# A change to a kernel

A Trainium2 kernel in raw Bass. Each change is traced through the code before it is run; then its result is given, and at the end why.

## The inputs

From the reference program:

~~~python
kernel_name = 'mk_early_fusion_d1_tok_img768_r4_eb64e7'
~~~

The reference program's inputs, by name, type and shape:

~~~text
x: float32 [32, 3, 64, 64]
txt: float32 [32, 128, 192]
L0_tok_ln_gamma: float32 [3840]
L0_tok_ln_beta: float32 [3840]
L0_tok_W: float32 [3840, 192]
L0_tok_b: float32 [192]
L0_attn_W_Q: float32 [12, 192, 64]
L0_attn_W_K: float32 [12, 192, 64]
L0_attn_W_V: float32 [12, 192, 64]
L0_attn_W_O: float32 [768, 192]
L0_ffn_Wr: float32 [192, 8]
L0_ffn_w1: float32 [8, 192, 768]
L0_ffn_b1: float32 [8, 768]
L0_ffn_w2: float32 [8, 768, 192]
L0_ffn_b2: float32 [8, 192]
~~~

## The kernel

This version passes the check below. Parts that the changes do not touch are left out, as marked.

~~~python
from contextlib import ExitStack
import concourse.bass as bass
from concourse import mybir
F32 = mybir.dt.float32
F16 = mybir.dt.float16
BF16 = mybir.dt.bfloat16
I32 = mybir.dt.int32
U32 = mybir.dt.uint32
ALU = mybir.AluOpType
ACT = mybir.ActivationFunctionType
X = mybir.AxisListType.X
P = 128
EPS = 1e-5
D = 192
NI, IT, TT = 32, 16, 128
SEQ = IT + TT
TOK = NI * SEQ
H, DH = 12, 64
HD = H * DH
NE, FF = 8, 768
CAP = int(TOK / NE * 1.5)
WC, EC, TC, ROW = D, D + 2, D + 3, D + 4
XP = 18
WS = 64.0
QS = 8.0
RS = 1024.0
NPAIR_A = 2
NPAIR = NPAIR_A + NI // 2
UNITS = 8
KB = [[(0, 0, 128)], [(128, 0, 64), (0, 64, 64)], [(64, 0, 128)]]
BLK = [P] * (CAP // P) + ([CAP % P] if CAP % P else [])
NB = len(BLK)
FB = CAP // P
HALF = CAP // 2
def head_of(pos):
    g, r = divmod(pos, 3)
    return 6 * (g // 2) + g % 2 + 2 * r
def build(nc, x, txt, gam, bet, wemb, bemb, wq, wk, wv, wo, wr, w1, b1, w2, b2, out):
    himg_d = nc.dram_tensor("himg_d", (NI * IT, D), F32, kind="Internal").ap()
    vimg_d = nc.dram_tensor("vimg_d", (NI * IT, 2, HD), F16, kind="Internal").ap()
    xg_d = nc.dram_tensor("xg_d", (NE * CAP, ROW), I32, kind="Internal").ap()
    with ExitStack() as ctx:
        def sb(name, shape, dt, c=ctx):
            return c.enter_context(nc.sbuf_tensor(name, shape, dt))
        def sem(name):
            return ctx.enter_context(nc.semaphore(name))
        def ps(name, shape, dt):
            return ctx.enter_context(nc.psum_tensor(name, shape, dt))
        ident = sb("ident", [P, P], F16)
# ... lines 50 to 52 left out
        tri = sb("tri", [P, P], F16)
        ones = sb("ones", [P, P], F16)
        rowmask = sb("rowmask", [P, 8, P], F16)
# ... lines 56 to 72 left out
        ops = ps("ops", [P, 512], F32)
        po = ps("po", [P, 512], F32)
        poh = po[:, :].bitcast(F16)
# ... lines 76 to 123 left out
        def load192(eng, dst, src, s):
            n = 0
            for b, parts in enumerate(KB):
                for r, p0, k in parts:
                    eng.dma_start(dst(b, p0, k), src(r, k)).then_inc(s, 16)
                    n += 1
            return n
        SPLITS = [(0, 0), (1, 1), (2, 0), (3, 1)]
        LDW = [16 * 6, 16 * 12, 16 * 6, 16 * (12 + 4)]
        def split_hi(a, n, what, place):
            a.wait_ge(ld_w[n], LDW[n])
            if what < 3:
                a.activation(wqkvh[:, what, 0:HD], stage[:, place, 0:HD], ACT.Copy, scale=QS)
                a.activation(wqkvh[:, what, HD:3 * HD], stage[:, place, HD:3 * HD], ACT.Copy, scale=WS).then_inc(sp_hi, 1)
            else:
                a.activation(wrh[:, :, :], wr32[:, :, :], ACT.Copy, scale=RS)
                a.activation(woh[:, :, :], stage[:, place, 0:6 * D].rearrange("p (c n) -> p c n", n=D),
                             ACT.Copy, scale=WS).then_inc(sp_hi, 1)
        def split_lo(v, n, what, place):
            v.wait_ge(ld_w[n], LDW[n])
            v.wait_ge(sp_hi, n + 1)
            if what < 2:
                v.scalar_tensor_tensor(wqkvl[:, what, 0:HD], stage[:, place, 0:HD], QS, wqkvh[:, what, 0:HD],
                                       ALU.mult, ALU.subtract)
                v.scalar_tensor_tensor(wqkvl[:, what, HD:3 * HD], stage[:, place, HD:3 * HD], WS,
                                       wqkvh[:, what, HD:3 * HD], ALU.mult, ALU.subtract).then_inc(sp_lo, 1)
            elif what == 3:
                v.scalar_tensor_tensor(wrl[:, :, :], wr32[:, 0:2, :], RS, wrh[:, 0:2, :], ALU.mult, ALU.subtract)
                v.scalar_tensor_tensor(wol[:, :, :], stage[:, place, 0:6 * D].rearrange("p (c n) -> p c n", n=D), WS,
                                       woh[:, :, :], ALU.mult, ALU.subtract).then_inc(sp_lo, 1)
        def evac_t(eng, w, odd):
            for q in range(odd, 8, 2):
                n = min(8, 60 - 8 * q)
                eng.wait_ge(e_tp, 8 * w + q + 1)
                if w and q == odd:
                    eng.wait_ge(e_ps, w)
                dst = tte[:, 8 * q:8 * q + n, :]
                src = ptp[odd][:, 0:n * P].rearrange("p (n q) -> p n q", n=n)
                if odd:
                    eng.tensor_copy(dst, src).then_inc(e_td, 1)
                else:
                    eng.activation(dst, src, ACT.Copy).then_inc(e_ta, 1)
        OFF = [(1, 1), (1, 0), (1, 2), (0, 1), (2, 1)]
        with nc.Block() as block:
# ... lines 168 to 211 left out
            def _(g):
                g.memset(ident[:, :], 0.0).then_inc(c_set, 1)
                g.memset(identb[:, :], 0.0).then_inc(c_set, 1)
                g.memset(maskt[:, :, :], 0.0).then_inc(c_set, 1)
                g.memset(maski[:, :, :], 0.0).then_inc(c_set, 1)
                g.memset(tri[:, :], 1.0).then_inc(c_set, 1)
                g.memset(ones[:, :], 1.0).then_inc(c_set, 1)
                g.memset(rowmask[:, :, :], 1.0).then_inc(c_set, 1)
                g.memset(seli[:, :], 1.0).then_inc(c_set, 1)
                g.memset(zrow[:, :, :], 0).then_inc(c_set, 1)
# ... lines 222 to 237 left out
                g.iota(iota8[:, :], pattern=[[1, NE]], base=0, channel_multiplier=0,
                       allow_small_or_imprecise_dtypes=True).then_inc(c_set, 1)
                g.iota(zid, pattern=[[P, NB], [1, 1]], base=TOK, channel_multiplier=1).then_inc(c_set, 1)
                g.wait_ge(c_set, 21)
# ... lines 242 to 262 left out
                for w in range(4):
                    g.wait_ge(e_nx, w + 1)
                    g.wait_ge(e_hi, w + 1)
                    if w >= 2:
                        g.wait_ge(e_tp, 8 * (w - 1))
                    g.tensor_tensor(nxl[:, w % 2], nx[:, :, :, :].rearrange("p s r c -> p s (r c)"), nxh[:, w % 2], ALU.subtract).then_inc(e_lo, 1)
                g.wait_ge(pref, 16 * (2 * NE + 2))
            @block.scalar
            def _(a):
                for n, (what, place) in enumerate(SPLITS[:2]):
                    split_hi(a, n, what, place)
                for h in range(2):
                    a.wait_ge(e_wg, 2 + h)
                    a.activation(weh[:, 15 * h:15 * h + 15, :], wg[:, 15 * h:15 * h + 15, :], ACT.Copy).then_inc(e_wh, 1)
                for w in range(4):
                    a.wait_ge(e_nx, w + 1)
                    if w >= 2:
                        a.wait_ge(e_tp, 8 * (w - 1))
                    a.activation(nxh[:, w % 2], nx[:, :, :, :].rearrange("p s r c -> p s (r c)"), ACT.Copy).then_inc(e_hi, 1)
                    if w >= 1:
                        evac_t(a, w - 1, 0)
# ... lines 284 to 287 left out
            def _(v):
# ... lines 289 to 308 left out
                for h in range(2):
                    v.wait_ge(e_wh, h + 1)
                    v.tensor_tensor(wel[:, 15 * h:15 * h + 15, :], wg[:, 15 * h:15 * h + 15, :],
                                    weh[:, 15 * h:15 * h + 15, :], ALU.subtract).then_inc(e_wl, 1)
                v.wait_ge(e_beta, 1)
                v.tensor_tensor(cb[:, :], po[:, 0:D], bb[:, :], ALU.add).then_inc(ec, 1)
                v.wait_ge(e_beta, 2)
                v.tensor_copy(b1t[:, :], pj[0][:, 0:NE * 6])
                v.wait_ge(e_rs, 1)
                def window(w):
                    if w:
                        v.wait_ge(e_lo, w)
                        v.wait_ge(e_hi, w)
                    rows = pad[:, :, :, 16 * w:16 * w + 16].rearrange("p c r w -> p (c r) w")
                    shifted = bass.AP(tensor=rows.tensor, offset=rows.offset, ap=[rows.ap[0], [1, 3], rows.ap[1], rows.ap[2]])
                    v.tensor_scalar(nx[:, :, :, :], shifted, emv[:, w, 0:1], ers[:, w:w + 1],
                                    ALU.subtract, ALU.mult).then_inc(e_nx, 1)
                window(0)
                window(1)
                for w in range(4):
# ... lines 329 to 334 left out
                    v.wait_ge(ec, 13)
                    v.scalar_tensor_tensor(him[:, w, :], ops[:, 0:D], 1.0 / WS, cb[:, :], ALU.mult, ALU.add).then_inc(e_him, 1)
            @block.tensor
            def _(pe):
# ... lines 339 to 377 left out
        att = ExitStack()
# ... lines 379 to 383 left out
        xn = sb("xn", [P, 2, D], F32, att)
        x16 = sb("x16", [P, 2, 2, 2 * D], F16, att)
# ... lines 386 to 400 left out
        at = sb("at", [P, 2, 2, 6, P], F16, att)
# ... lines 402 to 412 left out
        sm = sb("sm", [P, 8], F32, att)
        pk = sb("pk", [P, 2, 2], F32, att)
        ix = sb("ix", [P, 2, 2], F32, att)
        oh = sb("oh", [P, 2, 2, NE], F32, att)
        ma = sb("ma", [P, 4, NE], F16, att)
        mb = sb("mb", [P, 4, NE], F16, att)
        c4 = sb("c4", [P, 4 * NE], F32, att)
        pos = sb("pos", [P, 2, NE], F32, att)
        ohp = sb("ohp", [P, 2, 2, NE], F32, att)
        pk2 = sb("pk2", [P, 2, 2], F32, att)
        sl = sb("sl", [P, 2, 2], F32, att)
        ov = sb("ov", [P, 2, 2], F32, att)
        sli = sb("sli", [P, 2, 2], I32, att)
# ... lines 426 to 431 left out
        mimg = sb("mimg", [P, 4, NE], F16, att)
        ipre = sb("ipre", [P, NI * NE], F32, att)
        cimg = sb("cimg", [P, 4, NE], F32, att)
# ... lines 435 to 447 left out
        S = {n: sem(n) for n in names}
        def isb(p):
            return not isinstance(p, int) or p >= NPAIR_A
        def wait(eng, name, v):
            if isinstance(v, int) and v <= 0:
                return
            eng.wait_ge(S[name], v)
            if eng is nc.sync and not isinstance(v, int):
                fixed(eng)
        def fixed(eng):
            eng.nop(nofuse=True)
        class Chain:
            def __init__(self, name):
                self.name, self.n = name, 0
            def done(self, ins):
                ins.then_inc(S[self.name], 1)
                self.n = self.n + 1
                return ins
            def here(self, eng):
                eng.wait_ge(S[self.name], self.n)
        SLOTS = 11
        LAG_T, LAG_V = 2, 3
        def unit(u):
            return u // 4, u % 4
        def step_pe(pe, s, par, pre, pro, attn, post, place):
# ... lines 473 to 493 left out
            def transpose_x(p):
                wait(pe, "x16r", p + 1)
                wait(pe, "pjl", 10 * pp + 9)
                for j in range(2):
                    for b in range(3):
                        mm = pe.transpose(pjh[0][:, (3 * j + b) * P:(3 * j + b + 1) * P],
                                          x16[:, apar, j, b * P:(b + 1) * P], ident[:, :])
                mm.then_inc(S["xtp"], 1)
            for k in range(SLOTS):
# ... lines 503 to 533 left out
                        pe.transpose(bank[:, r * P:(r + 1) * P], ph[:, u % 2, r, :], ident[:, :])
                        mm = pe.transpose(bank[:, (3 + r) * P:(4 + r) * P], pl[:, u % 2, r, :], ident[:, :])
                    if isb(pa):
                        mm = pe.transpose(bank[:, 6 * P:7 * P], pi[:, u % 2, :, :, :].rearrange("p r t c -> p (r t c)"),
                                          ident[:, :])
                    mm.then_inc(S["ptd"], 1)
                if post:
                    post_pe(pe, k, pq, 1 - apar)
                if attn and LAG_V <= k:
                    u = k - LAG_V
                    j, g = unit(u)
                    wait(pe, "ptv" if u % 2 else "pta", 4 * pa + u // 2 + 1)
                    if u % 2 == 0:
                        wait(pe, "ond", 4 * pa + u // 2)
                    if u == 0 and isb(pa):
                        wait(pe, "vil", 16 * 12 * (pa - 1))
                    z = u % 2 * 192
                    if isb(pa):
                        for w in range(2):
                            mm = pe.matmul(ops[:, z:z + 192], pt[:, u % 2, 6, :],
                                           vi[:, apar, j, w, g, :, :].rearrange("p r d -> p (r d)"), start=w == 0, stop=False)
# ... lines 555 to 561 left out
                                       stop=st or r == 2)
                    mm.then_inc(S["pvd"], 1)
        TERMS = [(0, 0, 0), (0, 1, 1), (0, 2, 2), (1, 0, 0), (1, 1, 1)]
        def post_pe(pe, k, p, par):
            if k < 4:
                j, z = divmod(k, 2)
                wait(pe, *(("cpd", p) if k == 0 else ("ate", 4 * p + k)))
                wait(pe, "asl", 4 * p + 2 * j + 2)
                for c in range(6):
                    mm = pe.transpose(poh[:, c * P:(c + 1) * P], a16[:, par, j, z, c * P:(c + 1) * P], ident[:, :])
                mm.then_inc(S["atp"], 1)
            if k == 4:
                wait(pe, "ate", 4 * p + 4)
                for j in range(2):
                    n = 0
                    for c in range(6):
                        for z, w in ((0, woh), (0, wol), (1, woh)):
                            mm = pe.matmul(po[:, j * D:(j + 1) * D], at[:, j, z, c, :], w[:, c, :], start=n == 0, stop=n == 17)
                            n += 1
                mm.then_inc(S["wod"], 1)
            if k == 7:
                wait(pe, "h1d", p + 1)
                wait(pe, "l2l", p + 1)
                for j in range(2):
                    for b in range(3):
                        mm = pe.transpose(poh[:, (3 * j + b) * P:(3 * j + b + 1) * P], x2_of(p)[:, j, b * P:(b + 1) * P], ident[:, :])
                mm.then_inc(S["x2p"], 1)
            if k == 8:
                wait(pe, "x2e", p + 1)
                for j in range(2):
                    for n, (w, b, e) in enumerate(TERMS):
                        mm = pe.matmul(po[:, j * NE:(j + 1) * NE], x2t[:, e, j * P:(j + 1) * P], (wrh, wrl)[w][:, b, :],
                                       start=n == 0, stop=n == 4)
                mm.then_inc(S["rtd"], 1)
            if k == 10:
                wait(pe, "mhd", p + 1)
                if isb(p):
                    pe.matmul(po[:, 0:32], tri[:, :], ma[:, :, :].rearrange("p a e -> p (a e)"), start=True, stop=False)
                    mm = pe.matmul(po[:, 0:32], ones[:, :], mb[:, :, :].rearrange("p a e -> p (a e)"), start=False, stop=True)
                elif p == 0:
                    mm = pe.matmul(po[:, 0:NE], ident[:, :], mimg[:, 0, :], start=True, stop=True)
                else:
                    im = mimg[:, :, :].rearrange("p t e -> p (t e)")
                    pe.matmul(po[:, 0:32], tri[:, :], im, start=True, stop=True)
                    for q in range(8):
                        mm = pe.matmul(po[:, 32 * (q + 1):32 * (q + 2)], rowmask[:, q, :], im, start=True, stop=True)
                mm.then_inc(S["cud"], 1)
        def step_dve(v, ch, s, par, pre, pro, attn, post, place):
            pp, pa, pq, pr = s, s - 1, s - 2, s - 3
            apar = 1 - par
            def norm(b):
                j, hb = divmod(b, 2)
                wait(v, "pvd", 8 * pa + 2 * b + 2)
                wait(v, "exd", 8 * pa + 2 * b + 2)
                wait(v, "asl", 4 * pa + b - 1)
                wait(v, "ond", 4 * pa + b)
                v.reciprocal(ri[:, :], rs[:, j, 2 * hb:2 * hb + 2, :].rearrange("p g r -> p (g r)")).then_inc(S["rid"], 1)
                wait(v, "rid", 4 * pa + b + 1)
                v.tensor_tensor(a32[:, b % 2, :, :], ops[:, 0:384].rearrange("p (h d) -> p h d", h=6),
                                ri[:, :].unsqueeze(2).broadcast_to((P, 6, DH)), ALU.mult).then_inc(S["ond"], 1)
            for k in range(SLOTS + 1):
                if attn and k < UNITS:
# ... lines 624 to 626 left out
                    v.tensor_reduce(nm[:, k % 2, :], sps[k % 2][:, 0:3 * SEQ].rearrange("p (r c) -> p r c", r=3)[:, :, lo:SEQ],
                                    X, ALU.max, negate=True).then_inc(S["mxd"], 1)
                if attn and 1 <= k <= UNITS:
                    u = k - 1
                    wait(v, "exd", 8 * pa + u + 1)
                    wait(v, "ptd", 8 * pa + u - 1)
                    v.tensor_copy(ph[:, u % 2, :, :], p32[:, u % 2, :, IT:SEQ]).then_inc(S["phd"], 1)
                    if isb(pa):
                        v.tensor_copy(pi[:, u % 2, 0:3, 0, :], p32[:, u % 2, :, 0:IT]).then_inc(S["phi"], 1)
                if attn and k >= 5 and k % 2 == 1:
                    norm((k - 5) // 2)
                if place and k == 0:
                    place_dve(v, ch, pr)
                if pro and k < 10:
                    n = k
                    wait(v, "pjh", 10 * pp + n + 1)
                    bank = pj[k % 2]
                    if k < 6:
                        v.scalar_tensor_tensor(qk[:, par, 1, n, :, :, IT:SEQ], bank[:, :].rearrange("p (t j c) -> p t j c", t=2, j=2),
                                               1.0 / WS, qk[:, par, 0, n, :, :, IT:SEQ], ALU.mult, ALU.subtract).then_inc(S["pjl"], 1)
                    else:
                        j, hf = divmod(k - 6, 2)
                        v.scalar_tensor_tensor(v16[:, par, j, 1, hf * 384:(hf + 1) * 384], bank[:, 0:384], 1.0 / WS,
                                               v16[:, par, j, 0, hf * 384:(hf + 1) * 384], ALU.mult, ALU.subtract).then_inc(S["pjl"], 1)
                if attn and LAG_T <= k < LAG_T + UNITS and k % 2 == 1:
                    u = k - LAG_T
# ... lines 653 to 661 left out
                    ch.here(v)
                    fixed(v)
                    for j in range(2):
                        v.bn_aggr(mv[:, j, :], bst[:, j, :]).then_inc(S["stat"], 1)
                if pre and k == 4:
                    scaled(v, hin[:, (par + 1) % 2], mv, rstd, xn, s + 1, "rst", "x16r", "xna")
                if post and k < SLOTS:
                    post_dve(v, ch, k, pq)
        def evac_pt(f, pa, u):
            n = 7 if isb(pa) else 6
            return f(pt[:, u % 2, 0:n, :], ptp[u % 2][:, 0:n * P].rearrange("p (n c) -> p n c", n=n))
        def post_dve(v, ch, k, p):
            B = isb(p)
            if k == 4:
                wait(v, "wod", p + 1)
                wait(v, "hres_ld", 16 * (p + 1))
                wait(v, "outd", 32 * p)
                wait(v, "l2n", 2 * p)
                v.scalar_tensor_tensor(h1[:, :, :], po[:, 0:2 * D].rearrange("p (j n) -> p j n", j=2), 1.0 / WS, hres[:, p_par(p), :, :],
                                       ALU.mult, ALU.add).then_inc(S["h1d"], 1)
                wait(v, "h1d", p + 1)
                for j in range(2):
                    ch.done(v.bn_stats(bst2[:, j, :], h1[:, j, :]))
                ch.here(v)
                fixed(v)
                for j in range(2):
                    v.bn_aggr(mv2[:, j, :], bst2[:, j, :]).then_inc(S["st2"], 1)
            if k == 5:
                scaled(v, h1, mv2, rstd2, xn2, p, "l2r", "l2l", "l2n")
            if k == 8:
                wait(v, "rtd", p + 1)
                wait(v, "erd", p)
                ch.done(v.tensor_scalar(lg[:, :, :], po[:, 0:2 * NE].rearrange("p (j e) -> p j e", j=2), 1.0 / RS, None, ALU.mult))
                ch.here(v)
                fixed(v)
                for j in range(2):
# ... lines 698 to 700 left out
                for j in range(2):
                    ch.done(v.max_index(mi[:, j, :], mx[:, j, :], lg[:, j, :]))
                v.tensor_tensor(dl[:, :, :], mx[:, :, :], mx[:, :, 0:1].broadcast_to((P, 2, 8)), ALU.subtract).then_inc(S["dld"], 1)
                ch.here(v)
                t0 = 2 * p if not B else None
# ... lines 706 to 712 left out
                if B:
                    wait(v, "cud", p)
                    ch.done(v.tensor_tensor(ma[:, 0:2, :], oht[:, :, 0, :], oht[:, :, 1, :], ALU.add))
                    ch.here(v)
                    ch.done(v.tensor_copy(mb[:, 1:3, :], ma[:, 0:1, :].broadcast_to((P, 2, NE))))
                    v.tensor_tensor(mb[:, 3, :], ma[:, 0, :], ma[:, 1, :], ALU.add).then_inc(S["mhd"], 1)
                    ch.here(v)
                else:
                    v.tensor_tensor(mimg[:, t0:t0 + 2, :], oht[:, :, 0, :], oht[:, :, 1, :], ALU.add).then_inc(S["mhd"], 1)
            if k == 9:
                wait(v, "erd", p + 1)
                ch.done(v.tensor_reduce(sm[:, 0:2], exr[:, :, :], X, ALU.add))
                ch.here(v)
                ch.done(v.reciprocal(sm[:, 2:4], sm[:, 0:2]))
                ch.here(v)
                ch.done(v.tensor_tensor(pk[:, :, :], exr[:, :, 0:2], sm[:, 2:4].unsqueeze(2).broadcast_to((P, 2, 2)), ALU.mult))
# ... lines 729 to 736 left out
                ch.done(v.tensor_tensor(r_[:, :, WC:WC + 2].bitcast(F32), pk[:, :, :], sm[:, 6:8].unsqueeze(2).broadcast_to((P, 2, 2)), ALU.mult))
                ch.done(v.tensor_copy(r_[:, :, EC].bitcast(F32), (ix[:, :, 0] if B else iximg[:, 2 * p:2 * p + 2, 0])))
                if B:
                    ch.done(v.tensor_copy(r_[:, :, TC], tid[:, :]))
                    ch.here(v)
                    ch.done(v.tensor_scalar(tid[:, :], tid[:, :], float(2 * SEQ), None, ALU.add))
            if k == 10:
                wait(v, "cud", p + 1)
                if B:
                    wait(v, "sld", p)
                    v.tensor_copy(c4[:, :], po[:, 0:32]).then_inc(S["cpd"], 1)
                elif p == 0:
                    v.tensor_copy(cimg[:, 0, :], po[:, 0:NE]).then_inc(S["cpd"], 1)
                else:
                    wait(v, "cpd", 1)
                    ch.done(v.tensor_copy(ipre[:, :].rearrange("p (t j e) -> p t j e", t=4, j=8),
                                          po[:, 32:288].rearrange("p (j t e) -> p t j e", j=8, t=4)))
                    ch.here(v)
                    v.tensor_copy(cimg[:, :, :], po[:, 0:32].rearrange("p (t e) -> p t e", t=4)).then_inc(S["cpd"], 1)
        def place_dve(v, ch, p):
            wait(v, "cpd", p + 1)
            if isb(p):
                b0 = 2 * (p - 2)
                cur = tb[:, bass.ds(b0 * NE, NE)].unsqueeze(1).broadcast_to((P, 2, NE))
                cc = c4[:, :].rearrange("p (a e) -> p a e", a=4)
                ch.done(v.tensor_tensor(pos[:, :, :], cc[:, 0:2, :], cur, ALU.add))
                ch.done(v.tensor_tensor(tb[:, bass.ds((b0 + 1) * NE, 2 * NE)].rearrange("p (a e) -> p a e", a=2), cc[:, 2:4, :], cur, ALU.add))
                ch.here(v)
                ch.done(v.tensor_tensor(pos[:, :, :], pos[:, :, :],
                                        ipre[:, bass.ds(b0 * NE, 2 * NE)].rearrange("p (a e) -> p a e", a=2), ALU.add))
                ch.here(v)
                slots(v, ch, ohp[:, :, :, :], oh[:, :, :, :], pos[:, :, :], pk2[:, :, :], sl[:, :, :], ov[:, :, :],
                      ix[:, :, :], sli[:, :, :], 2, "sld", p)
            elif p == 1:
                ip = ipre[:, :].rearrange("p (t j e) -> p t j e", t=4, j=8)
                for t in range(1, 4):
                    tot = ipre[:, (8 * t - 1) * NE:8 * t * NE]
                    ch.here(v)
                    ch.done(v.tensor_tensor(cimg[:, t, :], cimg[:, t, :], tot, ALU.add))
                    i = v.tensor_tensor(ip[:, t], ip[:, t], tot.unsqueeze(1).broadcast_to((P, 8, NE)), ALU.add)
                    if t < 3:
                        ch.done(i)
                    else:
                        i.then_inc(S["sld"], 2)
        def slots(v, ch, ohp_, oh_, pos_, pk_, sl_, ov_, ix_, sli_, n, name, p, also=lambda: None):
            ch.done(v.tensor_tensor(ohp_, oh_, pos_.unsqueeze(2).broadcast_to((P, n, 2, NE)), ALU.mult))
            ch.here(v)
            ch.done(v.tensor_reduce(pk_, ohp_, X, ALU.add))
            ch.here(v)
            ch.done(v.scalar_tensor_tensor(sl_, ix_, float(CAP), pk_, ALU.mult, ALU.add))
            ch.done(v.tensor_scalar(ov_, pk_, float(CAP), 65536.0, ALU.is_ge, ALU.mult))
            also()
            ch.here(v)
            if p is not None:
                wait(v, "dsp", 64 * (p - 2))
            v.tensor_tensor(sli_, sl_, ov_, ALU.add).then_inc(S[name], 1)
        def p_par(p):
            return PAR[0]
        PAR = [0]
        def step_act(a, s, par, pre, pro, attn, post, place):
            pp, pa, pq = s, s - 1, s - 2
            for k in range(SLOTS + 1):
# ... lines 799 to 809 left out
                if pre and k == 10:
                    wait(a, "xtp", s + 2)
                    a.activation(xt[:, 1 - par, :, :].rearrange("p b (j c) -> p j b c", j=2),
                                 pjh[0][:, 0:6 * P].rearrange("p (j b c) -> p j b c", j=2, b=3), ACT.Copy).then_inc(S["xte"], 1)
                if pro and k < 10:
                    n = k
# ... lines 816 to 824 left out
                    if k < 6:
                        a.activation(qk[:, par, 0, n, :, :, IT:SEQ], bank[:, :].rearrange("p (t j c) -> p t j c", t=2, j=2),
                                     ACT.Copy, scale=1.0 / WS).then_inc(S["pjh"], 1)
                    else:
                        j, hf = divmod(k - 6, 2)
                        a.activation(v16[:, par, j, 0, hf * 384:(hf + 1) * 384], bank[:, 0:384], ACT.Copy,
                                     scale=1.0 / WS).then_inc(S["pjh"], 1)
                if attn and LAG_T <= k < LAG_T + UNITS and k % 2 == 0:
                    u = k - LAG_T
                    wait(a, "ptd", 8 * pa + u + 1)
                    wait(a, "pvd", 8 * pa + u - 1)
                    evac_pt(lambda o, i: a.activation(o, i, ACT.Copy), pa, u).then_inc(S["pta"], 1)
                if attn and k >= 5 and k % 2 == 1:
                    b = (k - 5) // 2
                    j, hb = divmod(b, 2)
                    wait(a, "ond", 4 * pa + b + 1)
                    if b == 0:
                        wait(a, "atp", 4 * (pa - 1))
                    a.activation(a16[:, 1 - par, j, 0, hb * 384:(hb + 1) * 384].rearrange("p (h d) -> p h d", h=6),
                                 a32[:, b % 2, :, :], ACT.Copy).then_inc(S["ash"], 1)
                if pre and k == 5:
                    wait(a, "xna", 2 * (s + 1) + 2)
                    wait(a, "xtp", s)
                    a.activation(x16[:, 1 - par, :, 0:D], xn[:, :, :], ACT.Copy).then_inc(S["xnh"], 1)
                if post:
                    p = pq
                    if k == 5:
                        wait(a, "l2n", 2 * p + 2)
                        if isb(p):
                            wait(a, "dsp", 64 * (p - 3))
                        a.activation(x2_of(p)[:, :, 0:D], xn2[:, :, :], ACT.Copy).then_inc(S["l2h"], 1)
                    if k < 4:
                        j, z = divmod(k, 2)
                        wait(a, "atp", 4 * p + k + 1)
                        a.activation(at[:, j, z, :, :], poh[:, 0:6 * P].rearrange("p (c q) -> p c q", c=6), ACT.Copy).then_inc(S["ate"], 1)
                    if k == 7:
                        wait(a, "x2p", p + 1)
                        a.activation(x2t[:, :, :].rearrange("p b (j c) -> p j b c", j=2),
                                     poh[:, 0:6 * P].rearrange("p (j b c) -> p j b c", j=2, b=3), ACT.Copy).then_inc(S["x2e"], 1)
                    if k == 8:
                        wait(a, "dld", p + 1)
                        a.activation(exr[:, :, :], dl[:, :, :], ACT.Exp).then_inc(S["erd"], 1)
        def inv_std(g, c, rstd_, mv_, var, name, p):
            wait(g, var, 2 * p + 2)
            fixed(g)
            c.done(g.tensor_scalar(rstd_, mv_[:, :, 1], EPS, None, ALU.add))
            c.here(g)
            g.tensor_tensor(rstd_, rstd_, halfc[:, 0:2], ALU.pow).then_inc(S[name], 1)
        def scaled(v, h_, mv_, rstd_, xn_, p, inv, split, name):
            wait(v, inv, p + 1)
            wait(v, split, p)
            fixed(v)
            for j in range(2):
                v.tensor_scalar(xn_[:, j, :], h_[:, j, :], mv_[:, j, 0:1], rstd_[:, j:j + 1], ALU.subtract, ALU.mult).then_inc(S[name], 1)
        def x2_of(p):
            return (rows[:, PAR[0], :, 0:D] if isb(p) else rimg[:, 2 * p:2 * p + 2, 0:D]).bitcast(F16)
        def step_pool(g, c, s, par, pre, pro, attn, post, place):
            pp, pa, pq, pr = s, s - 1, s - 2, s - 3
            apar = 1 - par
            def split_a(b):
                j, hb = divmod(b, 2)
                wait(g, "ash", 4 * pa + b + 1)
                dst = [a16[:, apar, j, z, hb * 384:(hb + 1) * 384].rearrange("p (h d) -> p h d", h=6) for z in range(2)]
                g.tensor_tensor(dst[1], a32[:, b % 2, :, :], dst[0], ALU.subtract).then_inc(S["asl"], 1)
            for k in range(SLOTS + 1):
                if pro and isb(pp) and k == 0:
# ... lines 891 to 896 left out
                if attn and 1 <= k <= UNITS:
                    u = k - 1
                    wait(g, "phd", 8 * pa + u + 1)
                    if isb(pa):
                        wait(g, "phi", 8 * (pa - 2) + u + 1)
                        g.tensor_tensor(pi[:, u % 2, 0:3, 1, :], p32[:, u % 2, :, 0:IT], pi[:, u % 2, 0:3, 0, :], ALU.subtract).then_inc(S["pli"], 1)
                        wait(g, "pli", 8 * (pa - 2) + u + 1)
                    g.tensor_tensor(pl[:, u % 2, :, :], p32[:, u % 2, :, IT:SEQ], ph[:, u % 2, :, :], ALU.subtract).then_inc(S["pll"], 1)
                if place and isb(pr) and 1 <= k <= 4:
                    j, kk = divmod(k - 1, 2)
                    if k == 1:
                        wait(g, "sld", pr + 1)
                    fixed(g)
                    g.indirect_dma_start(xg_d, bass.IndirectOffsetOnAxis(ap=sli[:, j, kk:kk + 1], axis=0),
                                         rows[:, apar, j, :], None, bounds_check=NE * CAP - 1, oob_is_err=False).then_inc(S["dsp"], 16)
                if attn and k >= 5 and k % 2 == 1:
                    split_a((k - 5) // 2)
                if pre and k == 3:
                    inv_std(g, c, rstd[:, :], mv, "stat", "rst", s + 1)
                if pre and k == 6:
                    x_ = x16[:, (par + 1) % 2]
                    wait(g, "xnh", s + 2)
                    g.tensor_tensor(x_[:, :, D:2 * D], xn[:, :, :], x_[:, :, 0:D], ALU.subtract).then_inc(S["x16r"], 1)
                if post and k == 5:
                    inv_std(g, c, rstd2[:, :], mv2, "st2", "l2r", pq)
                if post and k == 6:
                    wait(g, "l2h", pq + 1)
                    x_ = x2_of(pq)
                    g.tensor_tensor(x_[:, :, D:2 * D], xn2[:, :, :], x_[:, :, 0:D], ALU.subtract).then_inc(S["l2l"], 1)
                if pro and not isb(pp) and k == 8:
                    wait(g, "pjl", 10 * pp + 6)
                    g.tensor_copy(kimg[:, :, :, 256 * pp:256 * (pp + 1)].rearrange("p z m (j c) -> p z m j c", j=2),
                                  qk[:, par, :, :, 1, :, IT:SEQ]).then_inc(S["kcp"], 1)
        def h_of(p):
            if isb(p):
                return txt[bass.ds(2 * (p - 2), 2)].rearrange("t p n -> p t n")
            return himg_d[256 * p:256 * (p + 1)].rearrange("(t p) n -> p t n", t=2)
        out_i = out[0:TOK, :].rearrange("(b s) n -> b s n", s=SEQ)
        def step_sp(sp, s, par, pre, pro, attn, post, place):
            pp, pa, pq = s, s - 1, s - 2
            if pre:
# ... lines 938 to 972 left out
        def stages(s):
            return dict(pre=0 <= s + 1 < NPAIR, pro=0 <= s < NPAIR, attn=0 <= s - 1 < NPAIR, post=0 <= s - 2 < NPAIR,
                        place=0 <= s - 3 < NPAIR)
        def run(eng, f, chain=None):
# ... lines 977 to 1006 left out
        def finish_pool(g, c):
            g.wait_ge(S["init"], 2)
            for t in range(4):
                for kk in range(2):
                    g.indirect_dma_start(xg_d, bass.IndirectOffsetOnAxis(ap=slia[:, t, kk:kk + 1], axis=0), rimg[:, t, :], None,
                                         bounds_check=NE * CAP - 1, oob_is_err=False).then_inc(S["dsp"], 16)
            g.wait_ge(S["dsp"], 64 * (NPAIR - NPAIR_A + 2))
        with nc.Block() as block:
            @block.sync
            def _(sp):
                sp.wait_ge(S["init"], 1)
                run(sp, lambda s, par, st: step_sp(sp, s, par, **st))
                sp.wait_ge(S["outd"], 32 * NPAIR)
            @block.gpsimd
            def _(g):
# ... lines 1022 to 1034 left out
            def _(a):
                run(a, lambda s, par, st: step_act(a, s, par, **st))
            @block.vector
            def _(v):
                ch = Chain("chain")
                v.wait_ge(S["init"], 1)
                run(v, lambda s, par, st: step_dve(v, ch, s, par, **st), ch)
                finish_dve(v, ch)
            @block.tensor
            def _(pe):
                run(pe, lambda s, par, st: step_pe(pe, s, par, **st))
# ... lines 1046 to 1064 left out
        NX = (NB + 1) // 2
        NQ = 12
        F2AT = {0: 0, 2: 1, 4: 2, 6: 3, 8: 4, 9: 5, 11: 6}
        PREP0 = 7
        def m_sp(sp, t, par, prep, one, two):
            if prep:
# ... lines 1071 to 1076 left out
                for b, parts in enumerate(KB):
                    for r, p0, k in parts:
                        sp.dma_start(stage[p0:p0 + k, place, b * FF:(b + 1) * FF], w1[e, r:r + k, :].rearrange("o r n -> (o r) n")).then_inc(S["w1d"], 16)
                wait(sp, "xld", 32 * n)
                wait(sp, "gtp", NX * (n - 1))
                wait(sp, "sel", 2 * (n - 1))
                sp.dma_start(xg[:, place, 0:FB, :], xg_d[bass.ds(n * CAP, FB * P), :].rearrange("(b p) n -> p b n", p=P)).then_inc(S["xld"], 16)
                sp.dma_start(xg[0:CAP - FB * P, place, FB, :], xg_d[bass.ds(n * CAP + FB * P, CAP - FB * P), :]).then_inc(S["xld"], 16)
                wait(sp, "w2d", 16 * n)
                wait(sp, "w2ld", n - 1)
# ... lines 1087 to 1089 left out
                wait(sp, "y1d", NB * (n - 1))
                sp.dma_start(b2s[:, place, :], b2[e].broadcast_to((P, D))).then_inc(S["b2d"], 16)
        def m_pe(pe, t, par, prep, one, two):
            def rows_t(q):
                if q == 0:
                    wait(pe, "xld", 32 * (t + 2))
                wait(pe, "gte", NX * (t + 1) + q - 1)
                for b in range(2 * q, min(2 * q + 2, NB)):
                    for c in range(3):
                        o = xtb[q % 2][:, ((b % 2) * 3 + c) * P:((b % 2) * 3 + c) * P + BLK[b]]
                        mm = pe.transpose(o, xg[0:BLK[b], 1 - par, b, c * DH:(c + 1) * DH].bitcast(F16), ident[0:BLK[b], 0:BLK[b]])
                mm.then_inc(S["gtp"], 1)
# ... lines 1102 to 1129 left out
        def m_act(a, t, par, prep, one, two):
            def w1_hi():
                wait(a, "w1d", 16 * 4 * (t + 2))
                wait(a, "f1d", NQ * t)
                a.activation(w1h[:, 1 - par, :, :], stage[:, 1 - par, 0:3 * FF].rearrange("p (b n) -> p b n", b=3), ACT.Copy,
                             scale=WS).then_inc(S["w1hd"], 1)
            for q in range(NQ):
                if one:
# ... lines 1138 to 1145 left out
                    wait(a, "gld", NQ * t + q + 1)
                    a.activation(h16[:, par, 0, m, hf * HALF:(hf + 1) * HALF], g32[:, q % 2, :], ACT.Copy).then_inc(S["hhd"], 1)
                if one and q == 1:
                    wait(a, "w2d", 16 * (t + 1))
# ... lines 1150 to 1154 left out
                if two and q in F2AT:
# ... lines 1156 to 1158 left out
                    if u == 0:
                        wait(a, "sel", 2 * (tt + 1))
                        wait(a, "add", 16 * NB * tt)
                    a.activation(y2[0:n, u, :], y1[0:n, u % 2, :], ACT.Copy, scale=wsel[0:n, 1 - par, 2, u:u + 1]).then_inc(S["y2d"], 1)
            if prep and not one:
                w1_hi()
        def m_dve(v, ch, t, par, prep, one, two):
            def w1_lo():
                wait(v, "w1hd", t + 2)
                v.scalar_tensor_tensor(w1l[:, 1 - par, :, :], stage[:, 1 - par, 0:2 * FF].rearrange("p (b n) -> p b n", b=2), WS,
                                       w1h[:, 1 - par, 0:2, :], ALU.mult, ALU.subtract).then_inc(S["w1ld"], 1)
            def rows_e(q):
                wait(v, "gtp", NX * (t + 1) + q + 1)
                for b in range(2 * q, min(2 * q + 2, NB)):
                    i = v.tensor_copy(xgt[:, 1 - par, :, b * P:b * P + BLK[b]],
                                      xtb[q % 2][:, (b % 2) * 3 * P:((b % 2) * 3 + 3) * P].rearrange("p (c n) -> p c n", c=3)[:, :, 0:BLK[b]])
                i.then_inc(S["gte"], 1)
            def choose():
                wait(v, "xld", 32 * (t + 1))
                wait(v, "add", 16 * NB * (t - 1))
                x_ = xg[:, par]
                wt = [x_[:, :, WC + z].bitcast(F32) for z in range(2)]
                fixed(v)
                for z, op in ((0, ALU.is_equal), (1, ALU.not_equal)):
                    ch.done(v.scalar_tensor_tensor(wsel[:, par, z, :], x_[:, :, EC].bitcast(F32), iota8[:, bass.ds(t, 1)],
                                                   wt[z], op, ALU.mult))
                v.tensor_copy(tok[:, par, :, 0], x_[:, :, TC]).then_inc(S["sel"], 1)
                ch.here(v)
                v.tensor_tensor(wsel[:, par, 2, :], wsel[:, par, 0, :], wsel[:, par, 1, :], ALU.add).then_inc(S["sel"], 1)
# ... lines 1188 to 1216 left out
        def m_pool(g, t, par, prep, one, two):
            if two:
                tt = t - 1
                for u, n in enumerate(BLK):
                    wait(g, "y2d", NB * tt + u + 1)
                    if u == 0:
                        wait(g, "sel", 2 * (tt + 1))
                        wait(g, "add", 16 * NB * tt)
                    fixed(g)
                    g.indirect_dma_start(out, bass.IndirectOffsetOnAxis(ap=tok[0:n, 1 - par, u, :], axis=0),
                                         y2[0:n, u, :], None, compute_op=ALU.add).then_inc(S["add"], 16)
        def steps(eng, f, chain=None):
# ... lines 1229 to 1243 left out
            def _(sp):
                steps(sp, lambda *a: m_sp(sp, *a))
                sp.wait_ge(S["add"], 16 * NB * NE)
            @block.gpsimd
            def _(g):
                steps(g, lambda *a: m_pool(g, *a))
            @block.scalar
            def _(a):
                steps(a, lambda *b: m_act(a, *b))
            @block.vector
            def _(v):
                v.memset(xg[:, :, FB, :], 0).then_inc(S["xgz"], 1)
                ch = Chain("mchain")
                steps(v, lambda *a: m_dve(v, ch, *a), ch)
            @block.tensor
            def _(pe):
                steps(pe, lambda *a: m_pe(pe, *a))
INS = ["x", "txt", "L0_tok_ln_gamma", "L0_tok_ln_beta", "L0_tok_W", "L0_tok_b", "L0_attn_W_Q", "L0_attn_W_K", "L0_attn_W_V",
       "L0_attn_W_O", "L0_ffn_Wr", "L0_ffn_w1", "L0_ffn_b1", "L0_ffn_w2", "L0_ffn_b2"]
def kernel(**inputs):
# ... lines 1264 to 1268 left out
    for name in INS:
        a = np.ascontiguousarray(inputs[name])
        arrays[f"in_{name}"] = a
        args.append(nc.dram_tensor(f"in_{name}", a.shape, mybir.dt.from_np(a.dtype), kind="ExternalInput").ap())
    out = nc.dram_tensor("out", (TOK + CAP, D), F32, kind="ExternalOutput").ap()
# ... lines 1274 to 1277 left out
~~~

## The check

Each version is built for the chip and then run in the instruction-level simulator with its race detector on. The run must end, and the outputs must be finite and agree with the reference within bounds. A version can fail by a data race, a semaphore race, a deadlock, NaN or inf, wrong values, a read of memory that it has not written, or a refusal by the build. The simulator fills memory that was never written with NaN and refuses most reads of bytes that still belong to an earlier tile. The race detector takes semaphore waits and drains, with what follows from them, as order. Queue order serves between TensorE's matmuls and transposes, except in the row-tile case below; on another engine it does not order a compute instruction's write after an earlier compute instruction's read, whatever the distance. It also counts as data races, when nothing orders them, two engines on one PSUM bank and 32-partition quadrant, reads included; two matmuls from different row tiles of one tiling mode into one bank and quadrant; and two Pool instructions in which different Q7 cores both read or both write the same 16 partitions, the cores being counted from each operand's start partition. A wait on an engine's compute instruction covers its earlier compute instructions. Most reads of SBUF or PSUM bytes last written under another tensor's name are refused, padding included.

## Change 1, to the kernel above

~~~diff
--- before.py
+++ after.py
@@ -537,6 +537,8 @@
                         mm = pe.transpose(bank[:, 6 * P:7 * P], pi[:, u % 2, :, :, :].rearrange("p r t c -> p (r t c)"),
                                           ident[:, :])
                     mm.then_inc(S["ptd"], 1)
+                if place and k == (1 if isb(s - 3) else 0):
+                    count_pe(pe, s - 3)
                 if post:
                     post_pe(pe, k, pq, 1 - apar)
                 if attn and LAG_V <= k:
@@ -545,6 +547,8 @@
                     wait(pe, "ptv" if u % 2 else "pta", 4 * pa + u // 2 + 1)
                     if u % 2 == 0:
                         wait(pe, "ond", 4 * pa + u // 2)
+                    if u == 0 and place:
+                        wait(pe, "cpd", s - 2)
                     if u == 0 and isb(pa):
                         wait(pe, "vil", 16 * 12 * (pa - 1))
                     z = u % 2 * 192
@@ -565,7 +569,12 @@
         def post_pe(pe, k, p, par):
             if k < 4:
                 j, z = divmod(k, 2)
-                wait(pe, *(("cpd", p) if k == 0 else ("ate", 4 * p + k)))
+                if k == 0:
+                    wait(pe, "dld", p)
+                    if isinstance(p, int) and 0 < p < 3:
+                        wait(pe, "cpd", p)
+                else:
+                    wait(pe, "ate", 4 * p + k)
                 wait(pe, "asl", 4 * p + 2 * j + 2)
                 for c in range(6):
                     mm = pe.transpose(poh[:, c * P:(c + 1) * P], a16[:, par, j, z, c * P:(c + 1) * P], ident[:, :])
@@ -579,33 +588,35 @@
                             mm = pe.matmul(po[:, j * D:(j + 1) * D], at[:, j, z, c, :], w[:, c, :], start=n == 0, stop=n == 17)
                             n += 1
                 mm.then_inc(S["wod"], 1)
-            if k == 7:
+            if k == 8:
                 wait(pe, "h1d", p + 1)
                 wait(pe, "l2l", p + 1)
                 for j in range(2):
                     for b in range(3):
                         mm = pe.transpose(poh[:, (3 * j + b) * P:(3 * j + b + 1) * P], x2_of(p)[:, j, b * P:(b + 1) * P], ident[:, :])
                 mm.then_inc(S["x2p"], 1)
-            if k == 8:
+            if k == 9:
                 wait(pe, "x2e", p + 1)
                 for j in range(2):
                     for n, (w, b, e) in enumerate(TERMS):
                         mm = pe.matmul(po[:, j * NE:(j + 1) * NE], x2t[:, e, j * P:(j + 1) * P], (wrh, wrl)[w][:, b, :],
                                        start=n == 0, stop=n == 4)
                 mm.then_inc(S["rtd"], 1)
-            if k == 10:
-                wait(pe, "mhd", p + 1)
-                if isb(p):
-                    pe.matmul(po[:, 0:32], tri[:, :], ma[:, :, :].rearrange("p a e -> p (a e)"), start=True, stop=False)
-                    mm = pe.matmul(po[:, 0:32], ones[:, :], mb[:, :, :].rearrange("p a e -> p (a e)"), start=False, stop=True)
-                elif p == 0:
-                    mm = pe.matmul(po[:, 0:NE], ident[:, :], mimg[:, 0, :], start=True, stop=True)
-                else:
-                    im = mimg[:, :, :].rearrange("p t e -> p (t e)")
-                    pe.matmul(po[:, 0:32], tri[:, :], im, start=True, stop=True)
-                    for q in range(8):
-                        mm = pe.matmul(po[:, 32 * (q + 1):32 * (q + 2)], rowmask[:, q, :], im, start=True, stop=True)
-                mm.then_inc(S["cud"], 1)
+        def count_pe(pe, p):
+            wait(pe, "mhd", p + 1)
+            if isb(p):
+                wait(pe, "ond", 4 * (min(p + 2, NPAIR) if isinstance(p, int) else p + 2))
+                cc = ops[:, 384:416]
+                pe.matmul(cc, tri[:, :], ma[:, :, :].rearrange("p a e -> p (a e)"), start=True, stop=False)
+                mm = pe.matmul(cc, ones[:, :], mb[:, :, :].rearrange("p a e -> p (a e)"), start=False, stop=True)
+            elif p == 0:
+                mm = pe.matmul(po[:, 0:NE], ident[:, :], mimg[:, 0, :], start=True, stop=True)
+            else:
+                im = mimg[:, :, :].rearrange("p t e -> p (t e)")
+                pe.matmul(po[:, 0:32], tri[:, :], im, start=True, stop=True)
+                for q in range(8):
+                    mm = pe.matmul(po[:, 32 * (q + 1):32 * (q + 2)], rowmask[:, q, :], im, start=True, stop=True)
+            mm.then_inc(S["cud"], 1)
         def step_dve(v, ch, s, par, pre, pro, attn, post, place):
             pp, pa, pq, pr = s, s - 1, s - 2, s - 3
             apar = 1 - par
@@ -635,8 +646,6 @@
                         v.tensor_copy(pi[:, u % 2, 0:3, 0, :], p32[:, u % 2, :, 0:IT]).then_inc(S["phi"], 1)
                 if attn and k >= 5 and k % 2 == 1:
                     norm((k - 5) // 2)
-                if place and k == 0:
-                    place_dve(v, ch, pr)
                 if pro and k < 10:
                     n = k
                     wait(v, "pjh", 10 * pp + n + 1)
@@ -665,6 +674,8 @@
                         v.bn_aggr(mv[:, j, :], bst[:, j, :]).then_inc(S["stat"], 1)
                 if pre and k == 4:
                     scaled(v, hin[:, (par + 1) % 2], mv, rstd, xn, s + 1, "rst", "x16r", "xna")
+                if place and k == (2 if isb(pr) else 0):
+                    place_dve(v, ch, pr)
                 if post and k < SLOTS:
                     post_dve(v, ch, k, pq)
         def evac_pt(f, pa, u):
@@ -672,7 +683,11 @@
             return f(pt[:, u % 2, 0:n, :], ptp[u % 2][:, 0:n * P].rearrange("p (n c) -> p n c", n=n))
         def post_dve(v, ch, k, p):
             B = isb(p)
-            if k == 4:
+            if k < 4:
+                j, z = divmod(k, 2)
+                wait(v, "atp", 4 * p + k + 1)
+                v.tensor_copy(at[:, j, z, :, :], poh[:, 0:6 * P].rearrange("p (c q) -> p c q", c=6)).then_inc(S["ate"], 1)
+            if k == 5:
                 wait(v, "wod", p + 1)
                 wait(v, "hres_ld", 16 * (p + 1))
                 wait(v, "outd", 32 * p)
@@ -686,9 +701,9 @@
                 fixed(v)
                 for j in range(2):
                     v.bn_aggr(mv2[:, j, :], bst2[:, j, :]).then_inc(S["st2"], 1)
-            if k == 5:
+            if k == 6:
                 scaled(v, h1, mv2, rstd2, xn2, p, "l2r", "l2l", "l2n")
-            if k == 8:
+            if k == 9:
                 wait(v, "rtd", p + 1)
                 wait(v, "erd", p)
                 ch.done(v.tensor_scalar(lg[:, :, :], po[:, 0:2 * NE].rearrange("p (j e) -> p j e", j=2), 1.0 / RS, None, ALU.mult))
@@ -719,7 +734,7 @@
                     ch.here(v)
                 else:
                     v.tensor_tensor(mimg[:, t0:t0 + 2, :], oht[:, :, 0, :], oht[:, :, 1, :], ALU.add).then_inc(S["mhd"], 1)
-            if k == 9:
+            if k == 10:
                 wait(v, "erd", p + 1)
                 ch.done(v.tensor_reduce(sm[:, 0:2], exr[:, :, :], X, ALU.add))
                 ch.here(v)
@@ -740,22 +755,11 @@
                     ch.done(v.tensor_copy(r_[:, :, TC], tid[:, :]))
                     ch.here(v)
                     ch.done(v.tensor_scalar(tid[:, :], tid[:, :], float(2 * SEQ), None, ALU.add))
-            if k == 10:
-                wait(v, "cud", p + 1)
-                if B:
-                    wait(v, "sld", p)
-                    v.tensor_copy(c4[:, :], po[:, 0:32]).then_inc(S["cpd"], 1)
-                elif p == 0:
-                    v.tensor_copy(cimg[:, 0, :], po[:, 0:NE]).then_inc(S["cpd"], 1)
-                else:
-                    wait(v, "cpd", 1)
-                    ch.done(v.tensor_copy(ipre[:, :].rearrange("p (t j e) -> p t j e", t=4, j=8),
-                                          po[:, 32:288].rearrange("p (j t e) -> p t j e", j=8, t=4)))
-                    ch.here(v)
-                    v.tensor_copy(cimg[:, :, :], po[:, 0:32].rearrange("p (t e) -> p t e", t=4)).then_inc(S["cpd"], 1)
         def place_dve(v, ch, p):
-            wait(v, "cpd", p + 1)
+            wait(v, "cud", p + 1)
             if isb(p):
+                v.tensor_copy(c4[:, :], ops[:, 384:416]).then_inc(S["cpd"], 1)
+                wait(v, "cpd", p + 1)
                 b0 = 2 * (p - 2)
                 cur = tb[:, bass.ds(b0 * NE, NE)].unsqueeze(1).broadcast_to((P, 2, NE))
                 cc = c4[:, :].rearrange("p (a e) -> p a e", a=4)
@@ -767,7 +771,15 @@
                 ch.here(v)
                 slots(v, ch, ohp[:, :, :, :], oh[:, :, :, :], pos[:, :, :], pk2[:, :, :], sl[:, :, :], ov[:, :, :],
                       ix[:, :, :], sli[:, :, :], 2, "sld", p)
-            elif p == 1:
+            elif p == 0:
+                v.tensor_copy(cimg[:, 0, :], po[:, 0:NE]).then_inc(S["cpd"], 1)
+            else:
+                wait(v, "cpd", 1)
+                ch.done(v.tensor_copy(ipre[:, :].rearrange("p (t j e) -> p t j e", t=4, j=8),
+                                      po[:, 32:288].rearrange("p (j t e) -> p t j e", j=8, t=4)))
+                ch.here(v)
+                v.tensor_copy(cimg[:, :, :], po[:, 0:32].rearrange("p (t e) -> p t e", t=4)).then_inc(S["cpd"], 1)
+                wait(v, "cpd", 2)
                 ip = ipre[:, :].rearrange("p (t j e) -> p t j e", t=4, j=8)
                 for t in range(1, 4):
                     tot = ipre[:, (8 * t - 1) * NE:8 * t * NE]
@@ -848,20 +860,16 @@
                     a.activation(x16[:, 1 - par, :, 0:D], xn[:, :, :], ACT.Copy).then_inc(S["xnh"], 1)
                 if post:
                     p = pq
-                    if k == 5:
+                    if k == 6:
                         wait(a, "l2n", 2 * p + 2)
                         if isb(p):
                             wait(a, "dsp", 64 * (p - 3))
                         a.activation(x2_of(p)[:, :, 0:D], xn2[:, :, :], ACT.Copy).then_inc(S["l2h"], 1)
-                    if k < 4:
-                        j, z = divmod(k, 2)
-                        wait(a, "atp", 4 * p + k + 1)
-                        a.activation(at[:, j, z, :, :], poh[:, 0:6 * P].rearrange("p (c q) -> p c q", c=6), ACT.Copy).then_inc(S["ate"], 1)
-                    if k == 7:
+                    if k == 8:
                         wait(a, "x2p", p + 1)
                         a.activation(x2t[:, :, :].rearrange("p b (j c) -> p j b c", j=2),
                                      poh[:, 0:6 * P].rearrange("p (j b c) -> p j b c", j=2, b=3), ACT.Copy).then_inc(S["x2e"], 1)
-                    if k == 8:
+                    if k == 9:
                         wait(a, "dld", p + 1)
                         a.activation(exr[:, :, :], dl[:, :, :], ACT.Exp).then_inc(S["erd"], 1)
         def inv_std(g, c, rstd_, mv_, var, name, p):
@@ -902,9 +910,9 @@
                         g.tensor_tensor(pi[:, u % 2, 0:3, 1, :], p32[:, u % 2, :, 0:IT], pi[:, u % 2, 0:3, 0, :], ALU.subtract).then_inc(S["pli"], 1)
                         wait(g, "pli", 8 * (pa - 2) + u + 1)
                     g.tensor_tensor(pl[:, u % 2, :, :], p32[:, u % 2, :, IT:SEQ], ph[:, u % 2, :, :], ALU.subtract).then_inc(S["pll"], 1)
-                if place and isb(pr) and 1 <= k <= 4:
-                    j, kk = divmod(k - 1, 2)
-                    if k == 1:
+                if place and isb(pr) and 3 <= k <= 6:
+                    j, kk = divmod(k - 3, 2)
+                    if k == 3:
                         wait(g, "sld", pr + 1)
                     fixed(g)
                     g.indirect_dma_start(xg_d, bass.IndirectOffsetOnAxis(ap=sli[:, j, kk:kk + 1], axis=0),
@@ -913,16 +921,16 @@
                     split_a((k - 5) // 2)
                 if pre and k == 3:
                     inv_std(g, c, rstd[:, :], mv, "stat", "rst", s + 1)
-                if pre and k == 6:
-                    x_ = x16[:, (par + 1) % 2]
-                    wait(g, "xnh", s + 2)
-                    g.tensor_tensor(x_[:, :, D:2 * D], xn[:, :, :], x_[:, :, 0:D], ALU.subtract).then_inc(S["x16r"], 1)
                 if post and k == 5:
                     inv_std(g, c, rstd2[:, :], mv2, "st2", "l2r", pq)
                 if post and k == 6:
                     wait(g, "l2h", pq + 1)
                     x_ = x2_of(pq)
                     g.tensor_tensor(x_[:, :, D:2 * D], xn2[:, :, :], x_[:, :, 0:D], ALU.subtract).then_inc(S["l2l"], 1)
+                if pre and k == 7:
+                    x_ = x16[:, (par + 1) % 2]
+                    wait(g, "xnh", s + 2)
+                    g.tensor_tensor(x_[:, :, D:2 * D], xn[:, :, :], x_[:, :, 0:D], ALU.subtract).then_inc(S["x16r"], 1)
                 if pro and not isb(pp) and k == 8:
                     wait(g, "pjl", 10 * pp + 6)
                     g.tensor_copy(kimg[:, :, :, 256 * pp:256 * (pp + 1)].rearrange("p z m (j c) -> p z m j c", j=2),
~~~

### Trace

1. Hunks in order.
- step_pe: new `count_pe(pe, s - 3)` at k=1 (text pairs) or k=0 (image pairs); the `u == 0` PV matmul gains `wait(pe, "cpd", s - 2)`.
- post_pe: the k=0 wait on `cpd` becomes `dld` p, plus `cpd` p for p=1,2. The x2 transposes move 7→8, the router 8→9. The count block becomes `count_pe`, writing `ops[:, 384:416]` for text pairs behind a wait on `ond`.
- step_dve: `place_dve` moves to k=2 (text) or k=0 (image), after the `pre` block.
- post_dve: takes over the `poh`→`at` copy (`atp`, `ate`); its slots move 4→5, 5→6, 8→9, 9→10; the old k=10 block goes.
- place_dve: waits on `cud`, does the `c4`, `cimg`, `ipre` copies, increments `cpd`.
- step_act: `l2h` 5→6, `x2e` 7→8, `erd` 8→9; the `at` copy is removed.
- step_pool: dispatch DMAs move to k=3..6; `x16r` 6→7.

The deciding lines of `run`, `finish_dve`, the head of `step_pe`, and post_dve 706–712 and 729–736 are left out.

2. Can the post chain still finish within a step? PE k=0..3 transposes give `atp`, and DVE k=0..3 copies give `ate`. PE k=4 gives `wod`, DVE k=5 `h1d` and `st2`, Pool k=5 `l2r`, DVE k=6 `l2n`. ACT k=6 gives `l2h`, Pool k=6 `l2l`, PE k=8 `x2p`, ACT k=8 `x2e`, PE k=9 `rtd`. DVE k=9 gives `dld` and `mhd`, ACT k=9 `erd`, DVE k=10 the weights. PE at k needs `ate` 4p+k, from DVE slot k−1. Same-slot links need checking for cycles:
- Pool k=5 runs `split_a(0)` first, needing `ash` from ACT k=5 and `ond` from DVE `norm(0)`, which precedes post_dve at k=5.
- Pool k=6 `pll` needs `phd` from DVE k=6, which precedes `scaled`. ACT k=6 waits on `ptd` for u=4, whose inputs come from slot 5.
- ACT k=9 `ash` needs `norm(2)`, early in DVE k=9.

No cycle appears among these.

3. Do the `cpd`/`cud` waits close? Step 5 has pr=2, pa=4, pq=3. PE k=1 `count_pe(2)` waits on `mhd` 3 (DVE, step 4, k=9) and `ond` 16. `norm` runs at k=5,7,9,11, so pairs 0..3 give 16 by the end of step 4. DVE k=2 waits on `cud` 3 and makes `cpd` 3. PE k=3 waits on `cpd` s−2 = 3, which is met. At p=17 the value is 4·min(19,18) = 72, the total over 18 pairs. In step 3 `count_pe(0)` at k=0 precedes `post_pe(0, p=1)`, whose wait `cpd` 1 comes from DVE k=0. Step 4 does the same with `cpd` 2. The counts agree.

4. Does a new bank collision arise on `ops`? `ops` is 512 fp32, one bank. The Trainium skill, PSUM page, states that two engines on one bank and quadrant collide even at disjoint columns. The `ond` wait orders the count matmuls after the last `norm` read of pair p+1. The `c4` copy follows them through `cud`. The next PE write, PV at u=0, waits on `cpd`. Earlier PV matmuls are TensorE queue order. `start=True` clears the bank's bits, but no group is open at k=1, and PV restarts with `start=w == 0`. The next count's write follows the `c4` read through the PV wait, and through `ond`, which DVE increments later than that copy. This closes.

5. `po` at k=0. For text pairs the last reader in the previous step is the `lg` copy at DVE k=9. `dld` p is a later DVE instruction, so it covers that read. For `count_pe(0)` and `count_pe(1)`, `mhd` p+1 is also later than `lg`. ACT's `x2e` read precedes the router through `wait(pe, "x2e", p + 1)`. The `at` copies are fenced by `atp` and `ate`, and `h1` by `wod`. The k=8 transposes wait on `h1d`. The bank stays ordered.

6. `at` written by DVE: the copy of pair p against the PE reads of pair p−1. `atp` 4p+k+1 comes from a later PE instruction, and a wait covers earlier ones. The operand is a PSUM fp16 read into SBUF, which VectorE allows.

7. Which waits left with the removed k=10 block? They were `wait(v, "cud", p + 1)`, kept; `wait(v, "cpd", 1)`, kept; and `wait(v, "sld", p)`, not carried over. That wait guarded the `c4` write against the reads of `cc` in `place_dve(p−1)`. Are those reads still ordered? They are `ch.done` and followed by `ch.here(v)`, so they completed before later DVE work. The `c4` write is safe.

8. Did `sld` p also cover other accesses? The instruction that increments it is `v.tensor_tensor(sli_, sl_, ov_, ALU.add)`, reading `sl` and `ov`. It is not on the chain. `slots` of pair p rewrites `sl_` and `ov_`, which is a same-engine write after a read. Queue order does not serve there, so a covering wait is needed. One exists: `place_dve(p−1)` runs at k=2 of step p+2, and `mhd` p+1 is incremented at k=9 of that step, later on DVE. PE waits on it, then increments `cud` p+1, which DVE waits on. That chain covers the `sli` instruction. Chain waits at k=5 cover it too.

9. The p=1 increment `i.then_inc(S["sld"], 2)` writes `ip[:, 3]`. It now runs at step 4 k=0, and later chain waits cover it before any `ipre` read. The first `cimg[:, t, :]` update follows `wait(v, "cpd", 2)`. `sld` goes 2, then 3 at p=2, matching Pool's `wait(g, "sld", pr + 1)`.

10. Lifetimes of `oh`, `ix`, `ma`, `mb`. They are written at k=9 of step p+2 and read at k=1 and k=2 of step p+3. `ma` and `mb` are rewritten at k=9 behind `wait(v, "cud", p)`, and all four behind chain waits. `mimg` for `count_pe(1)` is covered by `mhd` 2. `count_pe(0)` reads `mimg[:, 0, :]` before pair 1 writes 2:4.

11. Dispatch DMAs read `rows[:, apar]`, completed at DVE k=10 of the previous step. `sld` is a later DVE increment and covers it. `wait(v, "dsp", 64 * (p - 2))` at k=2 needs DMAs from the previous step's k=3..6. ACT k=6 needs 64·(p−3), also from the previous step. Both are reachable, and each equals the total issued by the end of the previous step.

12. `x16r` at Pool k=7 follows `split_a(1)`, which needs `norm(1)` and `pvd` u=3 from PE k=6. `transpose_x` waits on `pjl` 10pp+9 (DVE k=8), so it lies after slot 8. No cycle forms. `mv2`, `rstd2`, `xn2` keep their waits.

13. The last step, s=20, has only `place`: PE counts at k=1 and DVE places at k=2. The PE loop header is printed as `for k in range(SLOTS)`, with the new call at the `if post:` level.

14. Weighing. No printed line yields a certain fault. The riskiest new access is the `c4` read of `ops[:, 384:416]` between PE writes to that bank, closed by `wait(pe, "cpd", s - 2)` and the `ond` wait. Residual risk lies in a race or hang through omitted lines. The version is expected to pass.

Verdict before the run: it passes the check (chance of passing: 66 in 100).

### Result

The version passed the check.

## Why change 1 passed

A near version failed with a data race:

~~~text
PsumBankConflict: PSUM bank conflict (core 0): PE WRITE(po) and the earlier DVE READ(po) both use PSUM bank 7, partitions 0-31, and nothing orders them: the earlier instruction is DVE instruction #324 and engine PE is only synchronized with DVE instructions through #323.
Prior Instruction I-4139 : DVE TensorCopy wait:S[chain]>=43 out=[dt.float32@cimg_set:[[32, 128], [1, 32]]] in=[dt.float32@po_set:[[512, 128], [1, 32]]]  update:S[chain]++1
[cut]
~~~

From that version to this one:

~~~diff
--- before.py
+++ after.py
@@ -417,4 +417,5 @@
         ma = sb("ma", [P, 4, NE], F16, att)
         mb = sb("mb", [P, 4, NE], F16, att)
+        c4 = sb("c4", [P, 4 * NE], F32, att)
         pos = sb("pos", [P, 2, NE], F32, att)
         ohp = sb("ohp", [P, 2, 2, NE], F32, att)
@@ -547,4 +548,6 @@
                     if u % 2 == 0:
                         wait(pe, "ond", 4 * pa + u // 2)
+                    if u == 0 and place:
+                        wait(pe, "cpd", s - 2)
                     if u == 0 and isb(pa):
                         wait(pe, "vil", 16 * 12 * (pa - 1))
@@ -603,5 +606,5 @@
             wait(pe, "mhd", p + 1)
             if isb(p):
-                wait(pe, "sld", p)
+                wait(pe, "ond", 4 * (min(p + 2, NPAIR) if isinstance(p, int) else p + 2))
                 cc = ops[:, 384:416]
                 pe.matmul(cc, tri[:, :], ma[:, :, :].rearrange("p a e -> p (a e)"), start=True, stop=False)
@@ -756,7 +759,9 @@
             wait(v, "cud", p + 1)
             if isb(p):
+                v.tensor_copy(c4[:, :], ops[:, 384:416]).then_inc(S["cpd"], 1)
+                wait(v, "cpd", p + 1)
                 b0 = 2 * (p - 2)
                 cur = tb[:, bass.ds(b0 * NE, NE)].unsqueeze(1).broadcast_to((P, 2, NE))
-                cc = ops[:, 384:416].rearrange("p (a e) -> p a e", a=4)
+                cc = c4[:, :].rearrange("p (a e) -> p a e", a=4)
                 ch.done(v.tensor_tensor(pos[:, :, :], cc[:, 0:2, :], cur, ALU.add))
                 ch.done(v.tensor_tensor(tb[:, bass.ds((b0 + 1) * NE, 2 * NE)].rearrange("p (a e) -> p a e", a=2), cc[:, 2:4, :], cur, ALU.add))
@@ -774,6 +779,6 @@
                                       po[:, 32:288].rearrange("p (j t e) -> p t j e", j=8, t=4)))
                 ch.here(v)
-                ch.done(v.tensor_copy(cimg[:, :, :], po[:, 0:32].rearrange("p (t e) -> p t e", t=4)))
-                v.sem_inc(S["cpd"], 1)
+                v.tensor_copy(cimg[:, :, :], po[:, 0:32].rearrange("p (t e) -> p t e", t=4)).then_inc(S["cpd"], 1)
+                wait(v, "cpd", 2)
                 ip = ipre[:, :].rearrange("p (t j e) -> p t j e", t=4, j=8)
                 for t in range(1, 4):
~~~

The rule comes from the check: two engines on one PSUM bank and quadrant race, reads included, unless a semaphore wait or drain orders them. The Trainium skill, "PSUM — Partial Sum Buffer", agrees: such pairs collide even at disjoint columns, and an increment signals completion when the producing engine instruction, or a drain, carries it, not a trailing sequencer instruction.

The change moves the `cimg` copy out of `po` into `place_dve` at k=0, the slot in which `post_pe` for p=2 transposes into `poh`, the same bank. Two lines order them: the copy ends in `.then_inc(S["cpd"], 1)`, and the PE runs `wait(pe, "cpd", p)` for `0 < p < 3`.

The near version had `ch.done(v.tensor_copy(cimg...))` followed by `v.sem_inc(S["cpd"], 1)`. Its message names that copy: I-4139 reads `po_set`, writes `cimg_set` and updates only `S[chain]`. The PE was synchronized through #323 while the copy is #324, so the separate increment did not cover it. The PE write is likely the first `poh` transpose of p=2; the message is cut there.

The text-pair count in `ops[:, 384:416]` is fenced by the `ond` wait and `wait(pe, "cpd", s - 2)`, and for the last pair by `mhd`. The near version had neither of the first two, but its printed message names `po`; removing one alone is not run. The simulator pass settles nothing about the chip.

The trace in hindsight. Steps 3 to 5 decided it. Step 3 counted `cpd` 1 and 2, the second of which the near version broke, without noting that the increment sits on the copy. Step 5 listed the readers of `po` without that copy.

Step 4 is false for the last pair in "The next count's write follows the `c4` read through the PV wait, and through `ond`": step 19 has no `attn`, so no PV wait runs there, and `count_pe(17)` waits on `ond` 72, which is reached in step 18, before that copy. What orders it is `wait(pe, "mhd", p + 1)`: `mhd` 18 is incremented at DVE k=9 of step 19, after the copy at k=2.

Steps 10, 11, 12 and 13 rested on left-out lines: the `oh` and `ix` writes, `r_`, the slot of `transpose_x`, and `run`. The result settles step 14's doubt about omitted lines, for the simulator.

To carry over. When a PSUM evacuation copy moves next to a TensorE write of the same bank, check that the semaphore the PE waits on is incremented by that copy, or by a later engine instruction, and not by a separate `sem_inc` with no wait on the copy and no drain before it.
